# A change to a kernel

A Trainium2 kernel in Tile. Each change is traced through the code before it is run; then its result is given, and at the end why.

## The inputs

From the reference program:

~~~python
kernel_name = 'mk_adaln_d2_jaxref_r4_a226e6'
~~~

The reference program's inputs, by name, type and shape:

~~~text
L0_attn_x: float32 [8, 1024, 256]
L0_attn_W_query: float32 [256, 256]
L0_attn_W_key: float32 [256, 256]
L0_attn_W_value: float32 [256, 256]
L0_attn_W_proj: float32 [256, 256]
L0_attn_b_proj: float32 [256]
L0_ffn_W_r: float32 [256, 256]
L0_ffn_W_k: float32 [256, 256]
L0_ffn_W_v: float32 [256, 256]
L0_ffn_mu_r: float32 [256]
L0_ffn_mu_k: float32 [256]
L0_c: float32 [8, 256]
L0_wmod: float32 [256, 1536]
L1_attn_Wq: float32 [256, 256]
L1_attn_Wk: float32 [256, 256]
L1_attn_Wv: float32 [256, 256]
L1_attn_Wo: float32 [256, 256]
L1_ffn_W: float32 [256, 256]
L1_ffn_b: float32 [256]
L1_ffn_lora_down: float32 [4, 100]
L1_ffn_lora_up: float32 [50, 4]
L1_ffn_down_aux: float32 [100, 256]
L1_ffn_up_aux: float32 [256, 50]
L1_c: float32 [8, 256]
L1_wmod: float32 [256, 1536]
~~~

## The kernel

This version passes the check below.

~~~python
from contextlib import ExitStack
import numpy as np
import concourse.bass as bass
import concourse.tile as tile
from concourse import mybir
from concourse._compat import with_exitstack
from concourse.masks import make_identity
F32 = mybir.dt.float32
F32R = mybir.dt.float32r
BF16 = mybir.dt.bfloat16
AF = mybir.ActivationFunctionType
ALU = mybir.AluOpType
B, T, D, H, DH = 8, 1024, 256, 16, 16
P = 128
NB = T // P
NBIG = -3.0e38
VW = 17
PRIO = 0
HACT = False
HB, YB, PTB, LAG, PAB, SMB = 4, 6, 3, 1, 3, 4
@with_exitstack
def kernel_body(
    ctx: ExitStack,
    tc: tile.TileContext,
    x_in,
    wq0, wk0, wv0, wp0, bp0,
    wr0, wkf0, wvf0, mur0, muk0,
    ct0, wmod0,
    wq1, wk1, wv1, wo1,
    wf1, bf1, ldT, luT, daux, uauxT,
    ct1, wmod1,
    rows, ones, rope,
    out,
    units=None,
):
    nc = tc.nc
    PE, ACT, DVE, POOL, SP = nc.tensor, nc.scalar, nc.vector, nc.gpsimd, nc.sync
    cp = ctx.enter_context(tc.tile_pool(name="cp", bufs=1))
    wp = ctx.enter_context(tc.tile_pool(name="wp", bufs=2))
    sp = ctx.enter_context(tc.tile_pool(name="sp", bufs=2))
    ps = ctx.enter_context(tc.tile_pool(name="ps", bufs=1, space=bass.MemoryType.PSUM))
    dp = ctx.enter_context(tc.tile_pool(name="dp", bufs=1, space=bass.MemoryType.DRAM))
    def pa(name):
        return ps.tile([P, 512], F32, tag="pa", name=name, bufs=PAB)
    def small(name):
        return sp.tile([P, D], F32, tag="small", name=name, bufs=2)
    ident = cp.tile([P, P], F32, tag="ident", name="ident")
    make_identity(nc, ident)
    mask = cp.tile([P, T], BF16, tag="mask", name="mask")
    POOL.memset(mask, 0.0)
    POOL.affine_select(mask[:, T - P :], mask[:, T - P :], [[-1, P]], ALU.is_ge, NBIG,
                       base=0, channel_multiplier=1)
    pw = cp.tile([P, 4], F32, tag="pw", name="pw")
    POOL.memset(pw, -0.5)
    NROW, MROW = 52, 52
    scr = {(l, i, n): dp.tile([4, 2, NROW, 2, T], F32R, tag=f"scr{n}{l}{i}", name=f"scr{n}{l}{i}")
           for l in range(2) for i in range(2) for n in "qk"}
    def init_rows(l, i):
        for n in "qk":
            POOL.dma_start(scr[l, i, n][:, :, 0:4], rows[l, "qk".index(n)])
    qt = [cp.tile([P, 2, T], F32R, tag=f"qt{i}", name=f"qt{i}") for i in range(3)]
    kt = [cp.tile([P, 2, T], F32R, tag=f"kt{i}", name=f"kt{i}") for i in range(2)]
    kz = [cp.tile([P, 2, T], F32R, tag=f"kz{i}", name=f"kz{i}") for i in range(2)]
    vt = [cp.tile([P, NB, 288], F32, tag=f"vt{i}", name=f"vt{i}") for i in range(2)]
    def init_q(i):
        for e in range(2):
            DVE.memset(qt[i][64 * e + 32 : 64 * e + 64].bitcast(F32), 0.0)
    def init_k(i):
        POOL.memset(kz[i].bitcast(F32), 0.0)
        POOL.dma_start(kt[i][MROW::64], ones)
    def init_v(i):
        POOL.memset(vt[i], 0.0)
        DVE.memset(vt[i][:, :, 0 : H * VW].rearrange("p j (h w) -> p j h w", w=VW)[:, :, :, 16:17], 1.0)
    x1 = [dp.tile([T, D], F32, tag=f"x1_{b}", name=f"x1_{b}") for b in range(B)]
    modT, gates, silu = {}, {}, {}
    def mod_start(l, ct):
        c = cp.tile([P, 2, B], F32, tag=f"mod_c{l}", name=f"mod_c{l}")
        SP.dma_start(c, ct.rearrange("(k p) b -> p k b", p=P))
        e = cp.tile([P, 2, B], F32, tag=f"mod_e{l}", name=f"mod_e{l}")
        ACT.activation(e, c, AF.Exp, scale=-1.0)
        DVE.tensor_scalar(e, e, 1.0, None, ALU.add)
        DVE.reciprocal(e, e)
        DVE.tensor_tensor(c, c, e, ALU.mult)
        silu[l] = c
        modT[l] = cp.tile([P, 4, 2, B], F32, tag=f"modT{l}", name=f"modT{l}")
        gates[l] = dp.tile([B, 2, D], F32, tag=f"gates{l}", name=f"gates{l}")
    def mod_part(l, wmod, ch):
        s, m = silu[l], modT[l]
        w = sp.tile([P, 2, D], F32, tag="wst", name=f"wmod{l}_{ch}")
        SP.dma_start(w, wmod.rearrange("(k p) n -> p k n", p=P)[:, :, ch * D : (ch + 1) * D])
        p = pa(f"pmod{l}_{ch}")
        fslot = {0: 0, 1: 1, 3: 2, 4: 3}
        if ch in fslot:
            for f in range(2):
                for k in range(2):
                    PE.matmul(p[:, f * B : (f + 1) * B], w[:, k, f * P : (f + 1) * P], s[:, k, :],
                              start=(k == 0), stop=(k == 1))
            DVE.tensor_scalar(m[:, fslot[ch], :, :], p[:, 0 : 2 * B].rearrange("p (f b) -> p f b", f=2),
                              1.0 if ch in (1, 4) else 0.0, None, ALU.add)
        else:
            for k in range(2):
                PE.matmul(p[:B, :D], s[:, k, :], w[:, k, :], start=(k == 0), stop=(k == 1))
            g = small(f"gate{l}_{ch}")[:B]
            DVE.tensor_copy(g, p[:B, :D])
            a = small(f"gabs{l}_{ch}")[:B]
            DVE.scalar_tensor_tensor(a, g, -1.0, g, ALU.mult, ALU.max)
            DVE.tensor_scalar(a, a, 0.25, None, ALU.max)
            DVE.tensor_scalar(g, g, 0.0, 2.0, ALU.is_ge, ALU.mult)
            DVE.scalar_tensor_tensor(g, g, 1.0, a, ALU.subtract, ALU.mult)
            SP.dma_start(gates[l][:, 0 if ch == 2 else 1, :], g)
    mu = cp.tile([P, 2, 2], F32, tag="mu", name="mu")
    SP.dma_start(mu[:, 0, :], mur0.rearrange("(k p) -> p k", p=P))
    SP.dma_start(mu[:, 1, :], muk0.rearrange("(k p) -> p k", p=P))
    def split(dst, src):
        DVE.tensor_copy(dst[:, 0], src)
        POOL.tensor_tensor(dst[:, 1], src, dst[:, 0].bitcast(F32), ALU.subtract)
    def weight(w, tag, name):
        raw = sp.tile([P, 2, D], F32, tag="wst", name=f"raw_{name}")
        SP.dma_start(raw, w.rearrange("(k p) n -> p k n", p=P))
        hl = wp.tile([P, 2, 2, D], F32R, tag=tag, name=f"w_{name}", bufs=1)
        split(hl, raw)
        return hl
    def gated(raw_src, g_bc, tag, name, scale=None):
        raw = sp.tile([P, 2, D], F32, tag="wst", name=f"rawg_{name}")
        SP.dma_start(raw, raw_src.rearrange("(k p) n -> p k n", p=P))
        wg = sp.tile([P, 2, D], F32, tag="wst", name=f"wg_{name}")
        gb = g_bc.unsqueeze(1).broadcast_to((P, 2, D))
        if scale is None:
            POOL.tensor_tensor(wg, raw, gb, ALU.mult)
        else:
            DVE.scalar_tensor_tensor(wg, raw, scale, gb, ALU.mult, ALU.mult)
        hl = wp.tile([P, 2, 2, D], F32R, tag=tag, name=f"wgs_{name}", bufs=1)
        split(hl, wg)
        return hl
    W = {}
    TERMS = ((0, 0), (0, 1), (1, 0))
    def layer_weights(l):
        if l == 0:
            W["q"], W["k"], W["v"] = (weight(w, t, f"{t}0") for w, t in ((wq0, "wq"), (wk0, "wk"), (wv0, "wv")))
        else:
            W["q"], W["k"], W["v"] = (weight(w, t, f"{t}1") for w, t in ((wq1, "wq"), (wk1, "wk"), (wv1, "wv")))
    def ffn_weights():
        W["r"], W["kf"] = weight(wr0, "wr", "r0"), weight(wkf0, "wkf", "kf0")
    wtot = dp.tile([D, D], F32, tag="wtot", name="wtot")
    def lora_weight():
        ld = small("ld")
        SP.dma_start(ld[:100, 0:4], ldT)
        da = small("da")
        SP.dma_start(da[:100, :], daux)
        p1 = pa("p_l1")
        PE.matmul(p1[:4, :D], ld[:100, 0:4], da[:100, :], start=True, stop=True)
        t1 = small("t1")
        DVE.tensor_copy(t1[:4, :], p1[:4, :D])
        lu = small("lu")
        SP.dma_start(lu[:4, 0:50], luT)
        p2 = pa("p_l2")
        PE.matmul(p2[:50, :D], lu[:4, 0:50], t1[:4, :], start=True, stop=True)
        t2 = small("t2")
        DVE.tensor_copy(t2[:50, :], p2[:50, :D])
        ua = small("ua")
        SP.dma_start(ua[:50, :], uauxT)
        wt = sp.tile([P, 2, D], F32, tag="wst", name="wt")
        SP.dma_start(wt, wf1.rearrange("(k p) n -> p k n", p=P))
        p3 = pa("p_l3")
        for k in range(2):
            PE.matmul(p3[:, k * D : (k + 1) * D], t2[:50, k * P : (k + 1) * P], ua[:50, :], start=True, stop=True)
        DVE.tensor_tensor(wt, wt, p3.rearrange("p (k n) -> p k n", k=2), ALU.add)
        SP.dma_start(wtot.rearrange("(k p) n -> p k n", p=P), wt)
    bias_bc = {}
    def bias_load(l, src):
        t = cp.tile([P, D], F32, tag=f"bias{l}", name=f"bias{l}")
        SP.dma_start(t, src.partition_broadcast(P))
        bias_bc[l] = t
    def layernorm_T(l, which, b, xt, name, ys):
        st = sp.tile([P, 4, 6], F32, tag="st", name=f"st_{name}")
        mv = sp.tile([P, 4, 2], F32, tag="mv", name=f"mv_{name}")
        for j in range(4):
            DVE.bn_stats(st[:, j, :], xt[:, j, :])
            DVE.bn_aggr(mv[:, j, :], st[:, j, :])
        yield
        rs = sp.tile([P, 4], F32, tag="rs", name=f"rs_{name}")
        DVE.tensor_scalar(rs, mv[:, :, 1], 1e-5, None, ALU.add)
        POOL.tensor_tensor(rs, rs, pw, ALU.pow)
        nb = sp.tile([P, 4], F32, tag="nb", name=f"nb_{name}")
        DVE.scalar_tensor_tensor(nb, mv[:, :, 0], -1.0, rs, ALU.mult, ALU.mult)
        xn = sp.tile([P, 4, D], F32, tag="xn", name=f"xn_{name}", bufs=1)
        for j in range(4):
            ACT.activation(xn[:, j, :], xt[:, j, :], AF.Identity, scale=rs[:, j : j + 1], bias=nb[:, j : j + 1])
        yield
        for k in range(2):
            pt = pa(f"ptr_{name}_{k}")
            for j in range(4):
                PE.transpose(pt[:, j * P : (j + 1) * P], xn[:, j, k * P : (k + 1) * P], ident)
            ACT.activation(ys[k], pt, AF.Identity,
                           scale=modT[l][:, 2 * which + 1, k, b : b + 1],
                           bias=modT[l][:, 2 * which, k, b : b + 1])
            yield
    def split_T(ys, name):
        hl = []
        for k in range(2):
            h = sp.tile([P, 512], F32R, tag="h2", name=f"h_{name}_{k}", bufs=HB)
            if HACT:
                ACT.copy(h, ys[k])
            else:
                DVE.tensor_copy(h, ys[k])
            lo = sp.tile([P, 512], F32R, tag="l2", name=f"l_{name}_{k}", bufs=HB)
            POOL.tensor_tensor(lo, ys[k], h.bitcast(F32), ALU.subtract)
            hl.append((h, lo))
        return hl
    def ytile(name):
        return sp.tile([P, 512], F32, tag="y2", name=name, bufs=YB)
    def proj_T(p, w, hl, m):
        with tc.high_priority(offset=PRIO):
            proj_T_(p, w, hl, m)
    def proj_T_(p, w, hl, m):
        n = 0
        for k in range(2):
            for wi, xi in TERMS:
                PE.matmul(p, w[:, wi, k, m * P : (m + 1) * P], hl[k][xi], start=(n == 0), stop=(n == 5))
                n += 1
    def proj_tok(p, w, hl, j):
        with tc.high_priority(offset=PRIO):
            proj_tok_(p, w, hl, j)
    def proj_tok_(p, w, hl, j):
        n = 0
        for k in range(2):
            for wi, xi in TERMS:
                PE.matmul(p, hl[k][xi][:, j * P : (j + 1) * P], w[:, wi, k, :], start=(n == 0), stop=(n == 5))
                n += 1
    def src_x(l, b):
        return x_in[b] if l == 0 else x1[b]
    def load_x(l, b, c, name):
        xt = sp.tile([P, 4, D], F32, tag="x", name=name, bufs=3)
        SP.dma_start(xt, src_x(l, b)[c * 512 : (c + 1) * 512, :].rearrange("(j p) d -> p j d", p=P))
        return xt
    def pre(u):
        l, b = divmod(u, B)
        if b == 0 and u != first:
            layer_weights(l)
            yield
        V = vt[u % 2]
        for c in range(2):
            tok = slice(c * 512, (c + 1) * 512)
            xt = load_x(l, b, c, f"xa_{u}_{c}")
            ys = [ytile(f"ya_{u}_{c}_{k}") for k in range(2)]
            yield from layernorm_T(l, 0, b, xt, f"a_{u}_{c}", ys)
            hl = split_T(ys, f"a_{u}_{c}")
            yield
            if l == 1:
                cs = sp.tile([P, 2, 512], F32, tag="sc", name=f"cs_{u}_{c}", bufs=1)
                SP.dma_start(cs, rope[:, :, tok].rearrange("s p t -> p s t"))
            for m in range(2):
                for n in ("q", "k"):
                    p = pa(f"p{n}_{u}_{c}_{m}")
                    proj_T(p, W[n], hl, m)
                    h = sp.tile([P, 512], F32R, tag="h2", name=f"{n}h_{u}_{c}_{m}", bufs=HB)
                    lo = sp.tile([P, 512], F32R, tag="l2", name=f"{n}l_{u}_{c}_{m}", bufs=HB)
                    if l == 0:
                        raw = ytile(f"raw{n}_{u}_{c}_{m}")
                        ACT.copy(raw, p)
                        DVE.tensor_copy(h, raw)
                        POOL.tensor_tensor(lo, raw, h.bitcast(F32), ALU.subtract)
                    else:
                        sw = ytile(f"sw{n}_{u}_{c}_{m}")
                        DVE.stream_shuffle(sw, p, SWAP)
                        t1 = ytile(f"rt{n}_{u}_{c}_{m}")
                        DVE.tensor_tensor(t1, p, cs[:, 0, :], ALU.mult)
                        POOL.tensor_tensor(sw, sw, cs[:, 1, :], ALU.mult)
                        POOL.tensor_tensor(t1, t1, sw, ALU.add)
                        ACT.copy(h, t1)
                        POOL.tensor_tensor(lo, t1, h.bitcast(F32), ALU.subtract)
                    dst = scr[l, u % 2, n].rearrange("g e r m t -> (g e) r m t")
                    for t, part in enumerate((h, lo, h) if n == "q" else (h, h, lo)):
                        SP.dma_start(dst[:, 4 + 16 * t : 20 + 16 * t, m, tok].bitcast(F32), part.bitcast(F32))
                    yield
            for jj in range(2):
                p = pa(f"pv_{u}_{c}_{jj}")
                for j2 in range(2):
                    proj_tok(p[:, j2 * D : (j2 + 1) * D], W["v"], hl, 2 * jj + j2)
                j0 = 4 * c + 2 * jj
                ACT.copy(
                    V[:, j0 : j0 + 2, 0 : H * VW].rearrange("p j (h w) -> p j h w", w=VW)[:, :, :, 0:DH],
                    p.rearrange("p (j h w) -> p j h w", j=2, w=DH),
                )
                yield
    QK = {}
    def aug(u, g):
        n = len(QK)
        Q, K = QK[u, g] = qt[n % 3], kt[n % 2]
        for e in range(2):
            SP.dma_start(Q[64 * e : 64 * e + NROW].bitcast(F32), scr[u // B, u % 2, "q"][g, e].bitcast(F32))
        return Q, K
    def rowmax(u, g):
        Q, K = aug(u, g)
        src = scr[u // B, u % 2, "k"]
        mx = sp.tile([P, 2, 2, 2, NB], F32, tag="mx", name=f"mx_{u}_{g}")
        for p in range(2):
            Z = kz[p]
            for e in range(2):
                SP.dma_start(Z[64 * e : 64 * e + NROW, e].bitcast(F32), src[g, e, :, p].bitcast(F32))
            if p == 1:
                for e in range(2):
                    SP.dma_start(K[64 * e : 64 * e + NROW].bitcast(F32), src[g, e].bitcast(F32))
            yield
            for i in range(NB):
                n = P * (i + 1)
                nh = 2 if n > 512 else 1
                w = n // nh
                for hf in range(nh):
                    sm = [ps.tile([P, 512], F32, tag="sm", name=f"sm_{u}_{g}_{p}_{i}_{e}_{hf}", bufs=SMB) for e in range(2)]
                    for e in range(2):
                        PE.matmul(sm[e][:, :w], Q[:, p, i * P : (i + 1) * P], Z[:, e, hf * w : (hf + 1) * w],
                                  start=True, stop=True)
                    for e in range(2):
                        dump = sp.tile([P, 512], BF16, tag="dump", name=f"dump_{u}_{g}_{p}_{i}_{e}_{hf}")
                        m0 = T - n + hf * w
                        DVE.tensor_tensor_reduce(dump[:, :w], sm[e][:, :w], mask[:, m0 : m0 + w], -1.0, 3.0e38,
                                                 ALU.add, ALU.min, mx[:, hf, e, p, i : i + 1])
                yield
        for e in range(2):
            DVE.tensor_tensor(mx[:, 0, e, :, 4:NB], mx[:, 0, e, :, 4:NB], mx[:, 1, e, :, 4:NB], ALU.min)
        pt = pa(f"pmx_{u}_{g}")
        PE.transpose(pt[:32, :P], mx[:, 0].rearrange("q e p i -> q (e p i)"), ident)
        mt = sp.tile([32, P], F32R, tag="mt", name=f"mt_{u}_{g}")
        DVE.tensor_copy(mt, pt[:32, :P])
        SP.dma_start(Q[MROW::64].rearrange("e p (i f) -> e (p i) f", f=P).bitcast(F32), mt.bitcast(F32))
    CTX, ANCHOR = {}, [None]
    def attend(u, g):
        kr = NROW + 1
        Q, K = QK[u, g]
        V = vt[u % 2]
        if g == 0:
            CTX[u] = dp.tile([2, 4, P, 512], F32, tag="ctx", name=f"ctx_{u}", bufs=2)
        pend = []
        def flush(pv, c, j, off, pt):
            for i4 in (3, 2, 1, 0):
                h = 8 * (i4 % 2) + 2 * g + i4 // 2
                PE.matmul(pv[32 * i4 : 32 * i4 + 32, off:512], V[:, j, VW * h : VW * h + 32],
                          pt[:, i4, 0 : 512 - off], start=(j == 0), stop=(j == 4 * c + 3))
            if j == 4 * c + 3:
                cu = sp.tile([P, 512], F32, tag="cu", name=f"cu_{u}_{g}_{c}", bufs=2)
                ACT.copy(cu, pv)
                SP.dma_start(CTX[u][c, g], cu)
        for c in range(2):
            pv = ps.tile([P, 512], F32, tag="pv", name=f"pvo_{u}_{g}_{c}", bufs=1)
            for j in range(4 * c + 4):
                off = max(0, P * j - 512 * c)
                w = 512 - off
                pt = sp.tile([P, 4, 512], F32, tag="pt", name=f"pt_{u}_{g}_{c}_{j}", bufs=PTB)
                n = 2 if w <= 256 else 1
                for p0 in range(0, 2, n):
                    st = [pa(f"st_{u}_{g}_{c}_{j}_{p0}_{e}") for e in range(2)]
                    for p in range(p0, p0 + n):
                        for e in range(2):
                            ANCHOR[0] = PE.matmul(
                                      st[e][:, (p - p0) * w : (p - p0 + 1) * w],
                                      K[64 * e : 64 * e + kr, p, j * P : (j + 1) * P],
                                      Q[64 * e : 64 * e + kr, p, 512 * c + off : 512 * c + 512], start=True, stop=True)
                    for e in range(2):
                        ACT.activation(pt[:, 2 * e + p0 : 2 * e + p0 + n, :w],
                                       st[e][:, : n * w].rearrange("k (p q) -> k p q", p=n), AF.Exp, scale=0.25)
                if P * j >= 512 * c:
                    POOL.affine_select(pt[:, :, 0:P], pt[:, :, 0:P], [[0, 4], [1, P]], ALU.is_ge, 0.0,
                                       base=0, channel_multiplier=-1)
                pend.append((pv, c, j, off, pt))
                if len(pend) > LAG:
                    flush(*pend.pop(0))
                yield
        for args in pend:
            flush(*args)
    CARRY = {}
    def post(u, halves=False):
        l, b = divmod(u, B)
        rdr = dp.tile([32, 512], F32, tag="rdr", name=f"rdr_{u}", bufs=2)
        def reciprocals(c0, c1):
            n = 64 * (c1 - c0)
            rec = sp.tile([P, P], F32, tag="rec", name=f"rec_{u}_{c0}")[:n]
            SP.dma_start(rec, CTX[u][c0:c1].rearrange("c g (i r) (a f) -> (c g i) r a f", r=32, f=P)[:, 16])
            DVE.reciprocal(rec, rec)
            SP.dma_start(rdr[16 * c0 : 16 * c1].rearrange("h (a f) -> (h a) f", f=P), rec)
        if not halves:
            reciprocals(0, 2)
        g_bc = sp.tile([P, 2, D], F32, tag="gbc", name=f"gbc_{u}", bufs=1)
        SP.dma_start(g_bc, gates[l][b].partition_broadcast(P))
        if l == 0:
            wo = gated(wp0, g_bc[:, 0], "wo", f"p_{u}")
            wf = gated(wvf0, g_bc[:, 1], "wf", f"v_{u}", scale=0.5)
        else:
            wo = gated(wo1, g_bc[:, 0], "wo", f"o_{u}")
            wf = gated(wtot, g_bc[:, 1], "wf", f"f_{u}")
        bb = sp.tile([P, D], F32, tag="bb", name=f"bb_{u}", bufs=1)
        POOL.tensor_tensor(bb, bias_bc[l], g_bc[:, l], ALU.mult)
        yield
        carry = None
        for c in range(2):
            if halves:
                reciprocals(c, c + 1)
            ctx_n = []
            for p in range(2):
                cx = ytile(f"cx_{u}_{c}_{p}")
                SP.dma_start(cx, CTX[u][c].rearrange("g (e p r) t -> p (g e) r t", p=2, r=32)[p, :, 0:DH])
                rb = ytile(f"rb_{u}_{c}_{p}")
                SP.dma_start(rb, rdr.rearrange("(c g e p) t -> c p (g e) t", c=2, g=4, e=2)[c, p]
                             .rearrange("h (o t) -> h o t", o=1).broadcast_to((8, DH, 512)))
                POOL.tensor_tensor(rb, cx, rb, ALU.mult)
                ctx_n.append(rb)
            yield
            hl = split_T(ctx_n, f"c_{u}_{c}")
            yield
            xt = load_x(l, b, c, f"xb_{u}_{c}")
            POOL.tensor_tensor(xt, xt, bb.unsqueeze(1).broadcast_to((P, 4, D)), ALU.add) if l == 0 else None
            for jj in range(2):
                p = pa(f"po_{u}_{c}_{jj}")
                for j2 in range(2):
                    proj_tok(p[:, j2 * D : (j2 + 1) * D], wo, hl, 2 * jj + j2)
                xs = xt[:, 2 * jj : 2 * jj + 2, :].rearrange("p j d -> p (j d)")
                DVE.tensor_tensor(xs, xs, p, ALU.add)
                yield
            ys = [ytile(f"yf_{u}_{c}_{k}") for k in range(2)]
            yield from layernorm_T(l, 1, b, xt, f"f_{u}_{c}", ys)
            if l == 0:
                new = sp.tile([P, 2, 1], F32, tag="carry", name=f"carry_{u}_{c}")
                for k in range(2):
                    ACT.copy(new[:, k, :], ys[k][:, 511:512])
                ds_ = []
                for k in range(2):
                    d = ytile(f"d_{u}_{c}_{k}")
                    DVE.tensor_tensor(d[:, 1:512], ys[k][:, 1:512], ys[k][:, 0:511], ALU.subtract)
                    if c == 0:
                        DVE.tensor_copy(d[:, 0:1], ys[k][:, 0:1])
                    else:
                        DVE.tensor_tensor(d[:, 0:1], ys[k][:, 0:1], carry[:, k, :], ALU.subtract)
                    ds_.append(d)
                carry = new
                yield
                mixed = []
                for s_ in range(2):
                    mixed.append([])
                    for k in range(2):
                        h = sp.tile([P, 512], F32R, tag="h2", name=f"mh_{u}_{c}_{s_}_{k}", bufs=HB)
                        lo = sp.tile([P, 512], F32R, tag="l2", name=f"ml_{u}_{c}_{s_}_{k}", bufs=HB)
                        t = ds_[k] if s_ == 1 else ytile(f"mx_{u}_{c}_{k}")
                        DVE.scalar_tensor_tensor(t, ds_[k], mum1[:, s_, k : k + 1], ys[k], ALU.mult, ALU.add)
                        DVE.tensor_copy(h, t)
                        POOL.tensor_tensor(lo, t, h.bitcast(F32), ALU.subtract)
                        mixed[s_].append((h, lo))
                    yield
                    if s_ == 0:
                        sig = sp.tile([P, 4, D], F32, tag="sc", name=f"sig_{u}_{c}", bufs=1)
                        for jj in range(2):
                            p = pa(f"pr_{u}_{c}_{jj}")
                            for j2 in range(2):
                                proj_tok(p[:, j2 * D : (j2 + 1) * D], W["r"], mixed[0], 2 * jj + j2)
                            ACT.activation(sig[:, 2 * jj : 2 * jj + 2, :], p.rearrange("p (j d) -> p j d", j=2),
                                           AF.Tanh, scale=0.5)
                            yield
                kas = []
                for m in range(2):
                    p = pa(f"pk_{u}_{c}_{m}")
                    proj_T(p, W["kf"], mixed[1], m)
                    kr_ = ytile(f"kr_{u}_{c}_{m}")
                    ACT.activation(kr_, p, AF.Relu)
                    POOL.tensor_tensor(kr_, kr_, kr_, ALU.mult)
                    kas.append(kr_)
                    yield
                hl = split_T(kas, f"k_{u}_{c}")
                yield
                for jj in range(2):
                    p = pa(f"pf_{u}_{c}_{jj}")
                    for j2 in range(2):
                        proj_tok(p[:, j2 * D : (j2 + 1) * D], wf, hl, 2 * jj + j2)
                    xs = xt[:, 2 * jj : 2 * jj + 2, :].rearrange("p j d -> p (j d)")
                    ss = sig[:, 2 * jj : 2 * jj + 2, :].rearrange("p j d -> p (j d)")
                    DVE.scalar_tensor_tensor(ss, ss, 1.0, p, ALU.add, ALU.mult)
                    POOL.tensor_tensor(xs, xs, ss, ALU.add)
                    yield
                SP.dma_start(x1[b][c * 512 : (c + 1) * 512, :].rearrange("(j p) d -> p j d", p=P), xt)
            else:
                hl = split_T(ys, f"f_{u}_{c}")
                POOL.tensor_tensor(xt, xt, bb.unsqueeze(1).broadcast_to((P, 4, D)), ALU.add)
                yield
                for jj in range(2):
                    p = pa(f"pf_{u}_{c}_{jj}")
                    for j2 in range(2):
                        proj_tok(p[:, j2 * D : (j2 + 1) * D], wf, hl, 2 * jj + j2)
                    xs = xt[:, 2 * jj : 2 * jj + 2, :].rearrange("p j d -> p (j d)")
                    DVE.tensor_tensor(xs, xs, p, ALU.add)
                    yield
                SP.dma_start(out[b, c * 512 : (c + 1) * 512, :].rearrange("(j p) d -> p j d", p=P), xt)
    SWAP = [(i // 16) * 16 + (i % 16 + 8) % 16 for i in range(32)]
    seq = list(range(2 * B)) if units is None else units
    first = seq[0]
    mum1 = cp.tile([P, 2, 2], F32, tag="mum1", name="mum1")
    def run(gen):
        n = 0
        for _ in gen:
            n += 1
        return n
    def chain(*gens):
        for g_ in gens:
            if g_ is not None:
                yield from g_
    def setup():
        init_v(1)
        for ch in (2, 3, 4, 5):
            mod_part(0, wmod0, ch)
            yield
        DVE.tensor_scalar(mum1, mu, -1.0, None, ALU.add)
        bias_load(0, bp0)
        bias_load(1, bf1)
        ffn_weights()
        yield
        init_rows(0, 1)
        for i in range(2):
            init_rows(1, i)
        mod_start(1, ct1)
        for ch in range(6):
            mod_part(1, wmod1, ch)
            yield
        lora_weight()
        yield
    init_v(0)
    init_q(0)
    for i in range(2):
        init_k(i)
    mod_start(0, ct0)
    layer_weights(0)
    for ch in (1, 0):
        mod_part(0, wmod0, ch)
    init_rows(0, 0)
    run(pre(first))
    run(rowmax(first, 0))
    init_q(1)
    init_q(2)
    LEAD = 16
    PINM, PINS = False, True
    POST0, POST1, PRE0, PRE1 = 22, 52, 2, 22
    NPIECE = {("pre", 0): 22, ("pre", 1): 22, ("post", 0): 37, ("post", 1): 23}
    class Stream:
        def __init__(self, gen, t0, t1, n, pin):
            self.pin = pin
            self.gen, self.t0, self.t1, self.n, self.done, self.live = gen, t0, t1, n, 0, True
        def advance(self, t):
            if self.pin and ANCHOR[0] is not None:
                with tc.issue_after(ANCHOR[0].ins):
                    self.emit(t)
            else:
                self.emit(t)
        def emit(self, t):
            want = (t + 1 - self.t0) * self.n / (self.t1 - self.t0) if t + 1 < self.t1 else 10**9
            while self.live and self.done < want:
                if next(self.gen, 0) is None:
                    self.done += 1
                else:
                    self.live = False
    def mstream(u, g):
        yield from rowmax(u, g)
    streams = [Stream(setup(), 0, 24, 12, False)]
    for s, u in enumerate(seq):
        for g in range(4):
            t = 48 * s + 12 * g - LEAD
            if s or g:
                streams.append(Stream(mstream(u, g), t, t + 12, 18, PINM))
        if s > 0:
            streams.append(Stream(post(seq[s - 1]), 48 * s + POST0, 48 * s + POST1, NPIECE["post", seq[s - 1] // B], PINS))
        if s + 1 < len(seq):
            streams.append(Stream(pre(seq[s + 1]), 48 * s + PRE0, 48 * s + PRE1, NPIECE["pre", seq[s + 1] // B], PINS))
    streams.sort(key=lambda x: x.t0)
    for st in streams:
        if st.t0 < 0:
            st.t0, st.t1 = 0, max(st.t1, 4)
    t = 0
    for u in seq:
        for g in range(4):
            for _ in attend(u, g):
                for st in streams:
                    if st.live and st.t0 <= t:
                        st.advance(t)
                t += 1
    for st in streams:
        run(st.gen)
    run(post(seq[-1], True))
def _rows():
    sl = (2.0 ** (-8.0 * np.arange(1, H + 1, dtype=np.float32) / np.float32(H))).astype(np.float32)
    m, ex = np.frexp(sl.astype(np.float64))
    hi = np.ldexp(np.round(m * 4096.0) / 4096.0, ex)
    lo = sl.astype(np.float64) - hi
    pos = np.arange(T, dtype=np.float64)
    a = np.zeros((2, 2, 4, 2, 4, 2, T), np.float64)
    for g in range(4):
        for e in range(2):
            for p in range(2):
                h = 8 * p + 2 * g + e
                for r, s in ((0, hi[h]), (2, lo[h])):
                    a[0, 0, g, e, r, p] = s
                    a[0, 0, g, e, r + 1, p] = -pos
                    a[0, 1, g, e, r, p] = pos
                    a[0, 1, g, e, r + 1, p] = s
    return a.astype(np.float32)
def _rope():
    inv = (np.float32(1.0) / np.float32(10000.0) ** (np.arange(0, DH, 2, dtype=np.float32) / np.float32(DH))).astype(np.float32)
    fr = np.outer(np.arange(T, dtype=np.float32), inv).astype(np.float32)
    emb = np.concatenate([fr, fr], axis=-1)
    cos, sin = np.cos(emb).T, np.sin(emb).T
    sin = sin * np.where(np.arange(DH) < DH // 2, -1.0, 1.0)[:, None]
    return np.ascontiguousarray(np.stack([np.tile(cos, (8, 1)), np.tile(sin, (8, 1))]).astype(np.float32))
def _consts():
    return ("rows", _rows()), ("ones", np.ones((2, 2, T), np.float32)), ("rope", _rope())
_INS = [
    ("x_in", "L0_attn_x", False),
    ("wq0", "L0_attn_W_query", False), ("wk0", "L0_attn_W_key", False), ("wv0", "L0_attn_W_value", False),
    ("wp0", "L0_attn_W_proj", False), ("bp0", "L0_attn_b_proj", False),
    ("wr0", "L0_ffn_W_r", True), ("wkf0", "L0_ffn_W_k", True), ("wvf0", "L0_ffn_W_v", True),
    ("mur0", "L0_ffn_mu_r", False), ("muk0", "L0_ffn_mu_k", False),
    ("ct0", "L0_c", True), ("wmod0", "L0_wmod", False),
    ("wq1", "L1_attn_Wq", True), ("wk1", "L1_attn_Wk", True), ("wv1", "L1_attn_Wv", True), ("wo1", "L1_attn_Wo", True),
    ("wf1", "L1_ffn_W", True), ("bf1", "L1_ffn_b", False),
    ("ldT", "L1_ffn_lora_down", True), ("luT", "L1_ffn_lora_up", True),
    ("daux", "L1_ffn_down_aux", False), ("uauxT", "L1_ffn_up_aux", True),
    ("ct1", "L1_c", True), ("wmod1", "L1_wmod", False),
]
def kernel(**inputs):
    import concourse.bacc as bacc
    from concourse.bass_utils import run_bass_kernel_spmd
    nc = bacc.Bacc("TRN2", target_bir_lowering=False, num_devices=1)
    arrays, args = {}, []
    for arg, name, flip in _INS:
        a = np.asarray(inputs[name])
        a = np.ascontiguousarray(a.T if flip else a)
        arrays[f"in_{arg}_dram"] = a
        args.append(nc.dram_tensor(f"in_{arg}_dram", a.shape, mybir.dt.from_np(a.dtype), kind="ExternalInput").ap())
    for arg, a in _consts():
        arrays[f"in_{arg}_dram"] = a
        args.append(nc.dram_tensor(f"in_{arg}_dram", a.shape, F32, kind="ExternalInput").ap())
    args.append(nc.dram_tensor("out_0_dram", (B, T, D), F32, kind="ExternalOutput").ap())
    with tile.TileContext(nc, schedule_with_timeline_sim=True) as tc:
        kernel_body(tc, *args)
    r = run_bass_kernel_spmd(nc, [arrays], core_ids=[0])
    return r.results[0]["out_0_dram"]
~~~

## The check

Each version is built for the chip and then run in the instruction-level simulator with its race detector on. The run must end, and the outputs must be finite and agree with the reference within bounds. A version can fail by a data race, a semaphore race, a deadlock, NaN or inf, wrong values, a read of memory that it has not written, or a refusal by the build. The simulator fills memory that was never written with NaN and refuses most reads of bytes that still belong to an earlier tile. Tile gives a tile its slot at its first write; tiles of one tag take their slots in the order in which the code first writes them, while other ready work may be reordered; a deadlock over slots is found when the kernel is built. The race detector takes semaphore waits and drains, with what follows from them, as order. Queue order serves between TensorE's matmuls and transposes, except in the row-tile case below; on another engine it does not order a compute instruction's write after an earlier compute instruction's read, whatever the distance. It also counts as data races, when nothing orders them, two engines on one PSUM bank and 32-partition quadrant, reads included; two matmuls from different row tiles of one tiling mode into one bank and quadrant; and two Pool instructions in which different Q7 cores both read or both write the same 16 partitions, the cores being counted from each operand's start partition. A wait on an engine's compute instruction covers its earlier compute instructions. Most reads of SBUF or PSUM bytes last written under another tensor's name are refused, padding included.

## Change 1, to the kernel above

~~~diff
--- before.py
+++ after.py
@@ -17,6 +17,8 @@
 VW = 17
 PRIO = 0
 HACT = False
+KLOAD = (1, 1)
+GW = 4752.0
 HB, YB, PTB, LAG, PAB, SMB = 4, 6, 3, 1, 3, 4
 @with_exitstack
 def kernel_body(
@@ -46,9 +48,9 @@
         return sp.tile([P, D], F32, tag="small", name=name, bufs=2)
     ident = cp.tile([P, P], F32, tag="ident", name="ident")
     make_identity(nc, ident)
-    mask = cp.tile([P, T], BF16, tag="mask", name="mask")
+    mask = cp.tile([P, 512], BF16, tag="mask", name="mask")
     POOL.memset(mask, 0.0)
-    POOL.affine_select(mask[:, T - P :], mask[:, T - P :], [[-1, P]], ALU.is_ge, NBIG,
+    POOL.affine_select(mask[:, 512 - P :], mask[:, 512 - P :], [[-1, P]], ALU.is_ge, NBIG,
                        base=0, channel_multiplier=1)
     pw = cp.tile([P, 4], F32, tag="pw", name="pw")
     POOL.memset(pw, -0.5)
@@ -293,37 +295,43 @@
     def rowmax(u, g):
         Q, K = aug(u, g)
         src = scr[u // B, u % 2, "k"]
-        mx = sp.tile([P, 2, 2, 2, NB], F32, tag="mx", name=f"mx_{u}_{g}")
         for p in range(2):
-            Z = kz[p]
             for e in range(2):
-                SP.dma_start(Z[64 * e : 64 * e + NROW, e].bitcast(F32), src[g, e, :, p].bitcast(F32))
-            if p == 1:
-                for e in range(2):
-                    SP.dma_start(K[64 * e : 64 * e + NROW].bitcast(F32), src[g, e].bitcast(F32))
-            yield
-            for i in range(NB):
-                n = P * (i + 1)
-                nh = 2 if n > 512 else 1
-                w = n // nh
-                for hf in range(nh):
-                    sm = [ps.tile([P, 512], F32, tag="sm", name=f"sm_{u}_{g}_{p}_{i}_{e}_{hf}", bufs=SMB) for e in range(2)]
+                SP.dma_start(kz[p][64 * e : 64 * e + NROW, e].bitcast(F32), src[g, e, :, p].bitcast(F32))
+        yield 1
+        for c in range(2):
+            mx = sp.tile([P, 2, 2, 4], F32, tag="mx", name=f"mx_{u}_{g}_{c}")
+            if c == 1:
+                ml = sp.tile([P, 2, 2, 4], F32, tag="mlo", name=f"mlo_{u}_{g}")
+            for p in range(2):
+                if (c, p) == KLOAD:
                     for e in range(2):
-                        PE.matmul(sm[e][:, :w], Q[:, p, i * P : (i + 1) * P], Z[:, e, hf * w : (hf + 1) * w],
-                                  start=True, stop=True)
-                    for e in range(2):
-                        dump = sp.tile([P, 512], BF16, tag="dump", name=f"dump_{u}_{g}_{p}_{i}_{e}_{hf}")
-                        m0 = T - n + hf * w
-                        DVE.tensor_tensor_reduce(dump[:, :w], sm[e][:, :w], mask[:, m0 : m0 + w], -1.0, 3.0e38,
-                                                 ALU.add, ALU.min, mx[:, hf, e, p, i : i + 1])
-                yield
-        for e in range(2):
-            DVE.tensor_tensor(mx[:, 0, e, :, 4:NB], mx[:, 0, e, :, 4:NB], mx[:, 1, e, :, 4:NB], ALU.min)
-        pt = pa(f"pmx_{u}_{g}")
-        PE.transpose(pt[:32, :P], mx[:, 0].rearrange("q e p i -> q (e p i)"), ident)
-        mt = sp.tile([32, P], F32R, tag="mt", name=f"mt_{u}_{g}")
-        DVE.tensor_copy(mt, pt[:32, :P])
-        SP.dma_start(Q[MROW::64].rearrange("e p (i f) -> e (p i) f", f=P).bitcast(F32), mt.bitcast(F32))
+                        SP.dma_start(K[64 * e : 64 * e + NROW].bitcast(F32), src[g, e].bitcast(F32))
+                for i in range(4):
+                    n = P * (4 * c + i + 1)
+                    w = n // (c + 1)
+                    for hf in range(c + 1):
+                        sm = ps.tile([P, 2, 512], F32, tag="sm", name=f"sm_{u}_{g}_{p}_{c}_{i}_{hf}", bufs=2)
+                        for e in range(2):
+                            PE.matmul(sm[:, e, :w], Q[:, p, (4 * c + i) * P : (4 * c + i + 1) * P],
+                                      kz[p][:, e, hf * w : (hf + 1) * w], start=True, stop=True)
+                        if hf < c:
+                            DVE.tensor_reduce(ml[:, p, :, i], sm[:, :, :w], mybir.AxisListType.X, ALU.max)
+                        else:
+                            for e in range(2):
+                                dump = sp.tile([P, 512], BF16, tag="dump", name=f"dump_{u}_{g}_{p}_{c}_{i}_{e}")
+                                DVE.tensor_tensor_reduce(dump[:, :w], sm[:, e, :w], mask[:, 512 - w :], -1.0, 3.0e38,
+                                                         ALU.add, ALU.min, mx[:, p, e, i : i + 1])
+                    yield n / P
+            if c == 1:
+                DVE.scalar_tensor_tensor(mx, ml, -1.0, mx, ALU.mult, ALU.min)
+            pt = pa(f"pmx_{u}_{g}_{c}")
+            PE.transpose(pt[:16, :P], mx.rearrange("q p e i -> q (p e i)"), ident)
+            mt = sp.tile([16, P], F32R, tag="mt", name=f"mt_{u}_{g}_{c}")
+            DVE.tensor_copy(mt, pt[:16, :P])
+            for p in range(2):
+                SP.dma_start(Q[MROW::64, p, c * 512 : (c + 1) * 512].bitcast(F32), mt[8 * p : 8 * p + 8].bitcast(F32))
+            yield 1
     CTX, ANCHOR = {}, [None]
     def attend(u, g):
         kr = NROW + 1
@@ -365,7 +373,7 @@
                 pend.append((pv, c, j, off, pt))
                 if len(pend) > LAG:
                     flush(*pend.pop(0))
-                yield
+                yield max(w, 200) / GW
         for args in pend:
             flush(*args)
     CARRY = {}
@@ -532,12 +540,11 @@
     run(rowmax(first, 0))
     init_q(1)
     init_q(2)
-    LEAD = 16
-    PINM, PINS = False, True
-    POST0, POST1, PRE0, PRE1 = 22, 52, 2, 22
+    LEAD, PINM, PINS = 1.3, False, True
+    POST0, POST1, PRE0, PRE1 = 1.8, 4.3, 0.2, 1.8
     NPIECE = {("pre", 0): 22, ("pre", 1): 22, ("post", 0): 37, ("post", 1): 23}
     class Stream:
-        def __init__(self, gen, t0, t1, n, pin):
+        def __init__(self, gen, t0, t1, n, pin=False):
             self.pin = pin
             self.gen, self.t0, self.t1, self.n, self.done, self.live = gen, t0, t1, n, 0, True
         def advance(self, t):
@@ -547,36 +554,32 @@
             else:
                 self.emit(t)
         def emit(self, t):
-            want = (t + 1 - self.t0) * self.n / (self.t1 - self.t0) if t + 1 < self.t1 else 10**9
+            want = (t - self.t0) * self.n / (self.t1 - self.t0) if t < self.t1 else 10**9
             while self.live and self.done < want:
-                if next(self.gen, 0) is None:
-                    self.done += 1
+                step = next(self.gen, 0)
+                if step == 0:
+                    self.live = False
                 else:
-                    self.live = False
-    def mstream(u, g):
-        yield from rowmax(u, g)
-    streams = [Stream(setup(), 0, 24, 12, False)]
+                    self.done += step or 1
+    streams = [Stream(setup(), 0, 2, 12)]
     for s, u in enumerate(seq):
         for g in range(4):
-            t = 48 * s + 12 * g - LEAD
+            t = 4 * s + g - LEAD
             if s or g:
-                streams.append(Stream(mstream(u, g), t, t + 12, 18, PINM))
+                streams.append(Stream(rowmax(u, g), t, t + 1, 75, PINM))
         if s > 0:
-            streams.append(Stream(post(seq[s - 1]), 48 * s + POST0, 48 * s + POST1, NPIECE["post", seq[s - 1] // B], PINS))
+            streams.append(Stream(post(seq[s - 1]), 4 * s + POST0, 4 * s + POST1, NPIECE["post", seq[s - 1] // B], PINS))
         if s + 1 < len(seq):
-            streams.append(Stream(pre(seq[s + 1]), 48 * s + PRE0, 48 * s + PRE1, NPIECE["pre", seq[s + 1] // B], PINS))
+            streams.append(Stream(pre(seq[s + 1]), 4 * s + PRE0, 4 * s + PRE1, NPIECE["pre", seq[s + 1] // B], PINS))
     streams.sort(key=lambda x: x.t0)
-    for st in streams:
-        if st.t0 < 0:
-            st.t0, st.t1 = 0, max(st.t1, 4)
-    t = 0
+    t = 0.0
     for u in seq:
         for g in range(4):
-            for _ in attend(u, g):
+            for step in attend(u, g):
+                t += step
                 for st in streams:
-                    if st.live and st.t0 <= t:
+                    if st.live and st.t0 < t:
                         st.advance(t)
-                t += 1
     for st in streams:
         run(st.gen)
     run(post(seq[-1], True))
~~~

### Trace

1. Hunks in order.
 - Constants: `KLOAD = (1, 1)`, `GW = 4752.0`.
 - Mask: `mask` goes from [P, 1024] to [P, 512]; the triangle moves to its last 128 columns.
 - `rowmax`: the loop is now c, then p, then i. Both `kz` loads come first. `mx` is [P,2,2,4] per c, and tag `mlo` is new. `sm` is one [P,2,512] tile with bufs=2. A `tensor_reduce` handles the lower half. The transpose has 16 rows, and two DMAs per c write Q row 52.
 - `attend` yields `max(w, 200) / GW`.
 - Streams: time is in groups, POST 1.8 to 4.3, PRE 0.2 to 1.8, LEAD 1.3. `emit` counts weights, and the clamp of negative `t0` is gone.

2. Mask. Does each masked read end on the triangle? For c=0, i=0: n=128, w=128, `mask[:, 384:]`, only the triangle. For c=0, i=3: w=512, the whole mask. For c=1, i=0: n=640, w=320, hf=1 covers keys 320..639 and reads `mask[:, 192:]`, whose last 128 columns meet keys 512..639. For c=1, i=3: w=512, the whole mask. The unmasked hf=0 covers keys 0..w-1 with w at most 512, all below query 512. The bounds are right.

3. PSUM. `sm` is 2*512*4 = 4096 bytes, two banks, times 2 is four. `pa` takes 3 and `pv` 1, so 8 of 8. `sm[:, e, :w]` starts at a bank boundary and holds at most 512 fp32, so each matmul stays in one bank. `tensor_reduce` reads [P,2,w] from PSUM with one tensor input, legal for VectorE, and writes [P,2] at stride 4 of `ml` in SBUF. Its positional order (axis, then op) lies in the builder and is not printed.

4. Values. `tensor_tensor_reduce` with scale -1 and min leaves mx = -max(s + mask). `ml` holds +max. `DVE.scalar_tensor_tensor(mx, ml, -1.0, mx, ALU.mult, ALU.min)` gives min(-ml, mx), the negated maximum over both halves. `ml[:, p, :, i]` is written for p 0..1, both e and i 0..3 at hf=0 of c=1, so all 16 words exist. `mx[:, p, e, i]` is likewise complete for each c. Both inputs start at partition 0, so the quadrant hazard does not arise.

5. Transposed order. `"q p e i -> q (p e i)"` puts (p,e,i) on row 8p+4e+i of `mt`. `mt[8*p : 8*p+8]` is then (e,i) by f, 1024 values. The destination `Q[MROW::64, p, c*512:(c+1)*512]` is partitions 52 and 116, 512 columns each, again e then i*128+f. The flat orders agree. Shapes are [2,512] against [8,128]. The passing code sends [32,128] to [2,16,128], so equal rank is not demanded, but its last dims were equal. Whether the builder divides 512 into 4x128 on its own is not shown. This stays a small build risk.

6. Does Q row 52 disturb the maximum matmuls? They read all 128 partitions of Q, but `kz` rows 52..63 and 116..127 stay zero from `POOL.memset(kz[i]...)`, as loads cover only `NROW` = 52 rows. Q row 52 starts at 0.0 through `init_q` and later holds finite maxima, so the product is 0. The c=0 DMA writes columns 0..511, while c=1 matmuls read 512..1023. `init_q(1)` and `init_q(2)` precede the streams.

7. Stream weights. rowmax yields 1, then 1+2+3+4 twice (20), 1, then 5+6+7+8 twice (52), 1: 75, matching the constant. Attend: c=0 gives 512+384+256+200 = 1352; c=1 gives 4*512+1352 = 3400; the total is 4752. So t grows by 1 per group.

8. Is `kt` overwritten too early? rowmax for group G runs from G-1.3 to G-0.3 and loads `kt[G%2]`, last used by attend G-2, which ends at t = G-1. At that point the stream wants 0.3*75 = 22.5. The K load comes after 1+20+1+26 = 48. Overshoot is at most 8, so the load is emitted after the last K read. The flushes after attend's last yield do not read K. For G=1, `t0` is -0.3 and the first tick 0.108 wants 30.6; `kt[1]` has no earlier user. Q slot G%3 was last read by attend G-3, ended at G-2, before G-1.3. This closes.

9. Is QK present at attend? rowmax G drains at the first tick at or after G-0.3. attend's last steps are 0.042 to 0.11 wide, so that tick falls before G. Successive rowmax streams meet at equal endpoints apart from rounding, and the sort runs the older first, so `len(QK)` and `kz` reuse follow group order.

10. Sentinel: `next(self.gen, 0)` returns 0 only at the end. `None == 0` is false and counts 1 through `step or 1`; n/P is at least 1.

11. pre and post. pre(u+1) writes `vt[(u+1)%2]` from 4s+0.2, after attend(u-1) ended at 4s. It writes `scr` after rowmax(u-1,3), finished by 4s-0.3, and is complete at 1.8, before rowmax(u+1,0) at 2.7. For pre(1), `init_v(1)` is setup's first piece, emitted at tick 0.108, before pre starts. `init_rows(0,1)` needs five pieces done, about t=0.83, well before 2.7. Gates, `mum1` and `W["r"]` exist by t=2, and post(0) starts at 5.8.

12. Slots where post and the next pre overlap. Post ends at 4.3, pre begins at 4.2. At tick 0.242 pre emits one piece (x load, stats), at 0.285 a second (`xn`), except in pre(8), whose first piece is `layer_weights(1)`. Post by then wants 36.8 of 37, so it has only the x1 store left, while pre's y2 tiles come at 0.392 or later, after post finishes in that tick. Tag `x` has 3 slots. CTX[u+1] is first written in c=1, j=0, past 0.285, while post(u-1) reads CTX at about piece 19 of 37. In this overlap no tile is held across a same-tag wrap, so no slot cycle appears here.

13. Tags `mx`, `mlo`, `mt` with two slots: rowmax streams are sequential and use at most one or two at a time. `sm` readers follow their matmuls with no yield between. SBUF shrinks: mask loses 1 KiB and mx shrinks.

14. Weighing. No ordering or value fault was found. The riskiest new access is the later K load against earlier attend reads, closed by `if (c, p) == KLOAD:` at weight 48 against 22.5. What remains is a build refusal over the DMA shape in step 5 or the argument order in step 3. The forecast is a pass.

Verdict before the run: it passes the check (chance of passing: 84 in 100).

### Result

The version passed the check.

## Why change 1 passed

A near version produced NaN or inf:

~~~text
NonfiniteError: dt.float32@st_0_0_1_4_0_0_1091_set:[[512, 128], [1, 512]]_acted has 84 nonfinite elements, 0.128173828125%
~~~

From that version to this one:

~~~diff
--- before.py
+++ after.py
@@ -18,4 +18,5 @@
 PRIO = 0
 HACT = False
+KLOAD = (1, 1)
 GW = 4752.0
 HB, YB, PTB, LAG, PAB, SMB = 4, 6, 3, 1, 3, 4
@@ -298,6 +299,4 @@
             for e in range(2):
                 SP.dma_start(kz[p][64 * e : 64 * e + NROW, e].bitcast(F32), src[g, e, :, p].bitcast(F32))
-        for e in range(2):
-            SP.dma_start(K[64 * e : 64 * e + NROW].bitcast(F32), src[g, e].bitcast(F32))
         yield 1
         for c in range(2):
@@ -306,4 +305,7 @@
                 ml = sp.tile([P, 2, 2, 4], F32, tag="mlo", name=f"mlo_{u}_{g}")
             for p in range(2):
+                if (c, p) == KLOAD:
+                    for e in range(2):
+                        SP.dma_start(K[64 * e : 64 * e + NROW].bitcast(F32), src[g, e].bitcast(F32))
                 for i in range(4):
                     n = P * (4 * c + i + 1)
@@ -315,6 +317,5 @@
                                       kz[p][:, e, hf * w : (hf + 1) * w], start=True, stop=True)
                         if hf < c:
-                            for e in range(2):
-                                DVE.tensor_reduce(ml[:, p, e, i:i+1], sm[:, e, :w], mybir.AxisListType.X, ALU.max)
+                            DVE.tensor_reduce(ml[:, p, :, i], sm[:, :, :w], mybir.AxisListType.X, ALU.max)
                         else:
                             for e in range(2):
~~~

`kt` has two buffers, so group G's K load overwrites keys that `attend` of group G-2 reads until t = G-1, while `rowmax` of G starts at G-1.3. Tile orders accesses by the order in which the code writes them, so a load written too early is synchronized perfectly and still supplies the wrong keys. That rule comes from the code and Tile's dependency tracking.

`if (c, p) == KLOAD:` puts the load after weight 1+20+1+26 = 48. At t = G-1 the stream wants 0.3*75 = 22.5, and the largest step is 8, so the load is written after the last old read.

The near version loaded K before the first `yield 1`. Group 2 starts at 0.7. Attend of group 0 reaches (1352+4*512)/4752 = 0.7155 after c=1, j=3, so that tick emits the load into `kt[0]`. The next scores are `st_0_0_1_4_0_0`, the tile in the message. Likely, group 2's keys with group 0's row maxima make the exponent overflow. The `tensor_reduce` lines differ too, but cannot alter K.

The trace in hindsight. Step 8 decided it, and its 48 against 22.5 recounts correctly. One figure is loose: step 11, "finished by 4s-0.3", holds only as a bound; rowmax(u-1,3) has t0 = 4s-2.3 and ends near 4s-1.3, which leaves more room. The pass settles step 5's doubt over [2,512] against [8,128] and step 3's over the argument order of `tensor_reduce`, as far as the build and simulator go; both rested on builder behaviour that is not printed. A run on the chip is not run.

To carry over. When a producer stream runs ahead into rotating persistent buffers, compute the emission point of each load and compare it with the last emission of the old buffer's reads; Tile's synchronization keeps the written order, even when that order is wrong.
